# A change to a kernel

A Trainium2 kernel in raw Bass. Each change is traced through the code before it is run; then its result is given, and at the end why.

## The inputs

From the reference program:

~~~python
kernel_name = 'mk_perceiver_d1_seqx_r4_3a2d67'
~~~

The reference program's inputs, by name, type and shape:

~~~text
x: float32 [64, 64, 256]
ctx_1024: float32 [64, 256, 256]
L0_xattn_Wq: float32 [256, 256]
L0_xattn_bq: float32 [256]
L0_xattn_Wk: float32 [256, 256]
L0_xattn_bk: float32 [256]
L0_xattn_Wv: float32 [256, 256]
L0_xattn_bv: float32 [256]
L0_xattn_Wo: float32 [256, 256]
L0_xattn_bo: float32 [256]
L0_attn_w_qkv: float32 [256, 768]
L0_attn_b_qkv: float32 [768]
L0_attn_w_out: float32 [256, 256]
L0_attn_b_out: float32 [256]
L0_ffn_w_gate: float32 [1024, 256]
L0_ffn_w_up: float32 [1024, 256]
L0_ffn_w_down: float32 [256, 1024]
~~~

## The kernel

This version passes the check below. Parts that the changes do not touch are left out, as marked.

~~~python
import concourse.bass as bass
from concourse import mybir
from contextlib import ExitStack
F32 = mybir.dt.float32
BF16 = mybir.dt.bfloat16
ALU = mybir.AluOpType
ACT = mybir.ActivationFunctionType
AX = mybir.AxisListType
P = 128
L = 64
S = 256
D = 256
H = 16
E = D // H
KT = D // P
PAIRS = H // 2
INNER = 1024
IT = INNER // P
EPS = 1e-5
ROUND = 12582912.0
def block_kernel(nc, x, ctx_t, wq, bq, wk, bk, wv, bv, wo, bo, w_qkv, b_qk, b_v2, w_out, b_out,
                 w_gate, w_up, w_down, ident, q_mask, q_mask8, o_mask, i_mask, causal, out):
    B = x.shape[0]
    NT = B * L // P
    x_v = x.rearrange("(t b) l d -> t (b l) d", b=2)
# ... lines 26 to 28 left out
    with ctx:
        def sb(name, shape, dt=F32):
            return ctx.enter_context(nc.sbuf_tensor(name, shape, dt))
        def sem(name):
            return ctx.enter_context(nc.semaphore(name))
        bank = [ctx.enter_context(nc.psum_tensor(f"bank{i}", [P, 512], F32)) for i in range(8)]
        id_sb = sb("id_sb", [P, P])
        qm_sb = sb("qm_sb", [P, 4])
        qm8_sb = sb("qm8_sb", [P, 8])
        om_sb = sb("om_sb", [P, 2])
        im_sb = sb("im_sb", [P, 2])
        ca_sb = sb("ca_sb", [P, L])
        minus_half = sb("minus_half", [P, 1])
        wq_sb = sb("wq_sb", [P, KT, D])
        wk_sb = sb("wk_sb", [P, KT, D])
        wv_sb = sb("wv_sb", [P, KT, D])
        wo_sb = sb("wo_sb", [P, KT, D])
        bq_sb = sb("bq_sb", [P, KT])
        bk_sb = sb("bk_sb", [P, KT])
        bv_sb = sb("bv_sb", [P, D])
# ... lines 49 to 59 left out
        xn = sb("xn", [P, D])
        x_sb = sb("x_sb", [P, D])
        c_sb = [sb(f"c_sb{s}", [P, KT, S]) for s in range(2)]
        xnT = sb("xnT", [P, KT, P])
        qT = sb("qT", [P, KT, P])
        qbd = [sb(f"qbd{s}", [P, KT, 4, L]) for s in range(2)]
        kT = sb("kT", [P, KT, S])
        v_sb = [sb(f"v_sb{s}", [P, 2, D]) for s in range(2)]
        nmax = sb("nmax", [P, PAIRS])
        rsum = sb("rsum", [P, PAIRS])
        rinv = sb("rinv", [P, PAIRS])
        probs = sb("probs", [P, PAIRS, S])
        probsT = sb("probsT", [P, PAIRS, 2, P])
        o_half = sb("o_half", [P, KT, L])
        oT = sb("oT", [P, KT, P])
        qkT = [sb(f"qkT{s}", [P, 2 * KT, P]) for s in range(2)]
        qbd8 = [sb(f"qbd8{s}", [P, KT, 8, P]) for s in range(2)]
# ... lines 77 to 112 left out
        const_set = sem("const_set")
        def on_all(b):
            return b.rearrange("(a n) -> a n", a=1).to_broadcast([P, D])
        k_of = lambda w: w.rearrange("(k p) o -> p k o", p=P)
        SET1 = [(wq_sb[:], k_of(wq)), (bq_sb[:], bq), (id_sb[:], ident),
                (wk_sb[:], k_of(wk)), (bk_sb[:], bk), (qm_sb[:], q_mask),
                (wv_sb[:], k_of(wv)), (bv_sb[:], on_all(bv)), (om_sb[:], o_mask),
                (wo_sb[:], k_of(wo)), (bo_sb[:], on_all(bo))]
        SET2 = [(wqkv_sb[:], k_of(w_qkv)), (bqk_sb[:], b_qk),
                (bv2_sb[:], on_all(b_v2)), (wout_sb[:], k_of(w_out)),
# ... lines 123 to 128 left out
        c_in = [sem(f"c_in{s}") for s in range(2)]
# ... lines 130 to 134 left out
        xt_ev = sem("xt_ev")
        q_mm = sem("q_mm")
        q_ev = sem("q_ev")
        qbd_done = sem("qbd_done")
        k_mm = sem("k_mm")
        k_ev = sem("k_ev")
        v_mm = sem("v_mm")
        v_ev = sem("v_ev")
        s_mm = sem("s_mm")
        max_done = sem("max_done")
        exp_done = sem("exp_done")
        inv_done = sem("inv_done")
        norm_done = sem("norm_done")
        t_mm = sem("t_mm")
        pt_dve = sem("pt_dve")
        pt_act = sem("pt_act")
        pv_mm = sem("pv_mm")
        oh_done = sem("oh_done")
        o_ev = sem("o_ev")
        y_mm = sem("y_mm")
        y_ev = sem("y_ev")
        kp, vp, op, mp = bank[0], bank[1], bank[2], bank[3]
        sp = bank[4:8]
        k_ps = kp[:].rearrange("p (m s) -> p m s", m=KT)
        v_ps = vp[:].rearrange("p (m s) -> p m s", m=2)
        o_ps = op[:, 0:KT * P].rearrange("p (m h q) -> p m h q", m=KT, h=2)
        xt_ps = mp[:, 0:D].rearrange("p (k t) -> p k t", k=KT)
        q_ps = mp[:, D:2 * D].rearrange("p (m t) -> p m t", m=KT)
        y_ps = mp[:, 0:D]
        y2_ps = bank[7][:, 0:D]
        rows = lambda g: slice(64 * (g % 2), 64 * (g % 2) + 64)
# ... lines 166 to 172 left out
        def pe_q(pe, t):
            pe.wait_ge(xt_ev, t + 1)
            for m in range(KT):
                for k in range(KT):
                    last = nc.tensor.matmul(q_ps[:, m, :], wq_sb[:, k, m * P:(m + 1) * P],
                                            xnT[:, k, :], start=k == 0, stop=k == KT - 1)
            last.then_inc(q_mm, 1)
        def pe_kv(pe, t, s):
            b = t * 2 + s
            pe.wait_ge(c_in[s], (t + 1) * 16)
            pe.wait_ge(k_ev, b * 2)
            for m in range(KT):
                for k in range(KT):
                    last = nc.tensor.matmul(k_ps[:, m, :], wk_sb[:, k, m * P:(m + 1) * P],
                                            c_sb[s][:, k, :], start=k == 0, stop=k == KT - 1)
            last.then_inc(k_mm, 1)
            pe.wait_ge(v_ev, b)
            for kh in range(2):
                for k in range(KT):
                    last = nc.tensor.matmul(v_ps[:, kh, :], c_sb[s][:, k, kh * P:(kh + 1) * P],
                                            wv_sb[:, k, :], start=k == 0, stop=k == KT - 1)
            last.then_inc(v_mm, 1)
        def pe_scores(pe, t, s):
            b = t * 2 + s
            pe.wait_ge(k_ev, b * 2 + 2)
            pe.wait_ge(qbd_done, b + 1)
            for g in range(4):
                m = g // 2
                for u in range(2):
                    last = nc.tensor.matmul(
                        sp[g][:, u * S:(u + 1) * S],
                        qbd[s][rows(g), m, 2 * u:2 * u + 2, :].rearrange("p a q -> p (a q)"),
                        kT[rows(g), m, :], start=True, stop=True)
                last.then_inc(s_mm, 1)
        def pe_transpose(pe, t, s):
            b = t * 2 + s
            for g in range(4):
                pe.wait_ge(norm_done, b * 4 + g + 1)
                for u in range(2):
                    for kh in range(2):
                        c = (2 * u + kh) * P
                        last = nc.tensor.transpose(sp[g][:, c:c + P],
                                                   probs[:, 2 * g + u, kh * P:(kh + 1) * P], id_sb[:])
                last.then_inc(t_mm, 1)
        def pe_pv(pe, t, s):
            b = t * 2 + s
            pe.wait_ge(v_ev, b + 1)
            pe.wait_ge(o_ev, b)
            for m in range(KT):
                if m == 0:
                    pe.wait_ge(pt_dve, b * 3 + 2)
                else:
                    pe.wait_ge(pt_dve, b * 3 + 3)
                    pe.wait_ge(pt_act, b + 1)
                for kh in range(2):
                    for c in range(4):
                        j = 4 * m + c
                        last = nc.tensor.matmul(op[32 * c:32 * c + 32, m * P:(m + 1) * P],
                                                v_sb[s][:, kh, 32 * j:32 * j + 32],
                                                probsT[:, j, kh, :], start=kh == 0, stop=kh == 1)
            last.then_inc(pv_mm, 1)
        def pe_out(pe, t, last_tile):
            pe.wait_ge(o_ev, t * 2 + 2)
            if not last_tile:
                pe.wait_ge(q_ev, t * 2 + 4)
            for k in range(KT):
                last = nc.tensor.matmul(y_ps, oT[:, k, :], wo_sb[:, k, :],
                                        start=k == 0, stop=k == KT - 1)
            last.then_inc(y_mm, 1)
        def dve_stats(v, t, src, arrived=None):
            if arrived is not None:
                v.wait_ge(arrived[0], arrived[1])
            v.wait_ge(stats_s[0], t * 3)
            v.wait_ge(xn_s[0], t)
            nc.vector.bn_stats(stat[:], src).then_inc(stats_s[0], 1)
            v.drain()
            nc.vector.bn_aggr(mv[:], stat[:]).then_inc(stats_s[0], 1)
            v.wait_ge(stats_s[0], t * 3 + 2)
            v.wait_ge(rstd_s[0], t)
            nc.vector.tensor_scalar(vare[:], mv[:, 1:2], EPS, None, ALU.add).then_inc(stats_s[0], 1)
        stats_s, xn_s, rstd_s = [stats], [xn_done], [rstd_done]
        def dve_xn(v, t, src, free, per_tile=1):
            v.wait_ge(rstd_s[0], t + 1)
            v.wait_ge(free, t * per_tile)
            nc.vector.tensor_scalar(xn[:], src, mv[:, 0:1], rstd[:, 0:1],
                                    ALU.subtract, ALU.mult).then_inc(xn_s[0], 1)
        def dve_v(v, t, s):
            v.wait_ge(v_mm, t * 2 + s + 1)
            nc.vector.tensor_tensor(v_sb[s][:], v_ps, bv_sb[:].unsqueeze(1).to_broadcast([P, 2, D]),
                                    ALU.add).then_inc(v_ev, 1)
        def dve_pt(v, t, s):
            b = t * 2 + s
            for g in range(3):
                v.wait_ge(t_mm, b * 4 + g + 1)
                nc.vector.tensor_copy(probsT[:, 2 * g:2 * g + 2, :, :].rearrange("p a b c -> p (a b c)"),
                                      sp[g][:]).then_inc(pt_dve, 1)
        def dve_o(v, t, s):
            b = t * 2 + s
            v.wait_ge(pv_mm, b + 1)
            v.wait_ge(o_ev, b)
            nc.vector.tensor_scalar(o_half[:], o_ps[:, :, 0, :], om_sb[:, 0:1], None,
                                    ALU.mult).then_inc(oh_done, 1)
            v.wait_ge(oh_done, b + 1)
            nc.vector.scalar_tensor_tensor(oT[:, :, s * L:(s + 1) * L], o_ps[:, :, 1, :],
                                           om_sb[:, 1:2], o_half[:], ALU.mult,
                                           ALU.add).then_inc(o_ev, 1)
        def dve_y(v, t):
            v.wait_ge(y_mm, t + 1)
            v.wait_ge(xb_done, t + 1)
            r = x_all[:, bass.ds(t, 1), :].rearrange("p a d -> p (a d)")
            nc.vector.tensor_tensor(r, y_ps, r, ALU.add).then_inc(y_ev, 1)
        def dve_softmax(v, t, s):
            b = t * 2 + s
            def inverse(g):
                v.wait_ge(exp_done, b * 8 + 2 * g + 2)
                nc.vector.reciprocal(rinv[:, 2 * g:2 * g + 2], rsum[:, 2 * g:2 * g + 2])\
                  .then_inc(inv_done, 1)
            for g in range(4):
                v.wait_ge(s_mm, b * 4 + g + 1)
                nc.vector.tensor_reduce(nmax[:, 2 * g:2 * g + 2],
                                        sp[g][:].rearrange("p (u s) -> p u s", u=2), AX.X, ALU.max,
                                        negate=True).then_inc(max_done, 1)
                if g >= 1:
                    inverse(g - 1)
            inverse(3)
        def act_xt(a, t):
            a.wait_ge(xt_mm, t + 1)
            nc.scalar.activation(xnT[:], xt_ps, ACT.Copy).then_inc(xt_ev, 1)
        def act_q(a, t):
            a.wait_ge(q_mm, t + 1)
            a.wait_ge(qbd_done, t * 2)
            for m in range(KT):
                nc.scalar.activation(qT[:, m, :], q_ps[:, m, :], ACT.Identity,
                                     bias=bq_sb[:, m:m + 1]).then_inc(q_ev, 1)
        def act_k(a, t, s):
            a.wait_ge(k_mm, t * 2 + s + 1)
            for m in range(KT):
                nc.scalar.activation(kT[:, m, :], k_ps[:, m, :], ACT.Identity,
                                     bias=bk_sb[:, m:m + 1]).then_inc(k_ev, 1)
        def act_pt(a, t, s):
            b = t * 2 + s
            a.wait_ge(t_mm, b * 4 + 4)
            nc.scalar.activation(probsT[:, 6:8, :, :].rearrange("p a b c -> p (a b c)"), sp[3][:],
                                 ACT.Copy).then_inc(pt_act, 1)
        def act_exp(a, t, s):
            b = t * 2 + s
            for g in range(4):
                a.wait_ge(max_done, b * 4 + g + 1)
                for u in range(2):
                    j = 2 * g + u
                    nc.scalar.activation(probs[:, j, :], sp[g][:, u * S:(u + 1) * S], ACT.Exp,
                                         bias=nmax[:, j:j + 1],
                                         accum_out=rsum[:, j:j + 1]).then_inc(exp_done, 1)
        def pool_rstd(p, t):
            p.wait_ge(stats_s[0], t * 3 + 3)
            p.wait_ge(xn_s[0], t)
            nc.gpsimd.tensor_tensor(rstd[:], vare[:], minus_half[:], ALU.pow).then_inc(rstd_s[0], 1)
        def pool_xb(p, t):
            p.wait_ge(x_in, (t + 1) * 16)
            nc.gpsimd.tensor_tensor(x_all[:, bass.ds(t, 1), :].rearrange("p a d -> p (a d)"),
                                    x_sb[:], bo_sb[:], ALU.add).then_inc(xb_done, 1)
        def pool_qbd(p, t, s):
            p.wait_ge(q_ev, t * 2 + 2)
            if not isinstance(t, int) or t > 0:
                p.wait_ge(s_mm, t * 8 + 4 * s - 4)
            nc.gpsimd.tensor_tensor(
                qbd[s][:], qT[:, :, s * L:(s + 1) * L].unsqueeze(2).to_broadcast([P, KT, 4, L]),
                qm_sb[:].unsqueeze(1).unsqueeze(3).to_broadcast([P, KT, 4, L]),
                ALU.mult).then_inc(qbd_done, 1)
        def pool_norm(p, t, s):
            b = t * 2 + s
            for g in range(4):
                p.wait_ge(inv_done, b * 4 + g + 1)
                pr = probs[:, 2 * g:2 * g + 2, :]
                nc.gpsimd.tensor_tensor(pr, pr, rinv[:, 2 * g:2 * g + 2].unsqueeze(2)
                                        .to_broadcast([P, 2, S]), ALU.mult).then_inc(norm_done, 1)
        with nc.Block() as block:
            @block.sync
            def _(sp_):
                sp_.dma_start(x_sb[:], x_v[0]).then_inc(x_in, 16)
                sp_.dma_start(c_sb[0][:], c_v[0, 0]).then_inc(c_in[0], 16)
                for dst, src in SET1:
                    sp_.dma_start(dst, src).then_inc(w1_in, 16)
                sp_.dma_start(c_sb[1][:], c_v[0, 1]).then_inc(c_in[1], 16)
                for dst, src in SET2:
                    sp_.dma_start(dst, src).then_inc(w2_in, 16)
                for dst, src in SET3:
                    sp_.dma_start(dst, src).then_inc(w3_in, 16)
                with sp_.Fori(0, NT - 1) as t:
                    sp_.wait_ge(xn_done, t + 1)
                    sp_.wait_ge(xb_done, t + 1)
                    sp_.dma_start(x_sb[:], x_v[bass.ds(t + 1, 1)].rearrange("a p d -> (a p) d"))\
                       .then_inc(x_in, 16)
                    for s in range(2):
                        sp_.wait_ge(v_mm, t * 2 + s + 1)
                        sp_.dma_start(c_sb[s][:], c_v[bass.ds(t + 1, 1), s].rearrange(
                            "a p k s -> (a p) k s")).then_inc(c_in[s], 16)
            @block.tensor
            def _(pe):
                pe.wait_ge(w1_in, 16 * len(SET1))
                pe_xt(pe, 0)
                pe_q(pe, 0)
                pe_kv(pe, 0, 0)
                pe_scores(pe, 0, 0)
                def body(t, last):
                    pe_kv(pe, t, 1)
                    pe_transpose(pe, t, 0)
                    pe_pv(pe, t, 0)
                    if not last:
                        pe_xt(pe, t + 1)
                    pe_scores(pe, t, 1)
                    if not last:
                        pe_q(pe, t + 1)
                        pe_kv(pe, t + 1, 0)
                    pe_transpose(pe, t, 1)
                    pe_pv(pe, t, 1)
                    pe_out(pe, t, last)
                    if not last:
                        pe_scores(pe, t + 1, 0)
                body(0, False)
                with pe.Fori(1, NT - 1) as t:
                    body(t, False)
                body(NT - 1, True)
            @block.vector
            def _(v):
                nc.vector.memset(minus_half[:], -0.5).then_inc(const_set, 1)
                nc.vector.memset(ones[:], 1.0).then_inc(const_set, 1)
                dve_stats(v, 0, x_sb[:], (x_in, 16))
                dve_xn(v, 0, x_sb[:], xt_mm)
                v.wait_ge(w1_in, 16 * len(SET1))
                dve_v(v, 0, 0)
                dve_softmax(v, 0, 0)
                def body(t, last):
                    if not last:
                        dve_stats(v, t + 1, x_sb[:], (x_in, (t + 2) * 16))
                    dve_v(v, t, 1)
                    dve_pt(v, t, 0)
                    dve_o(v, t, 0)
                    if not last:
                        dve_xn(v, t + 1, x_sb[:], xt_mm)
                    dve_softmax(v, t, 1)
                    if not last:
                        dve_v(v, t + 1, 0)
                    dve_pt(v, t, 1)
                    dve_o(v, t, 1)
                    dve_y(v, t)
                    if not last:
                        dve_softmax(v, t + 1, 0)
                body(0, False)
                with v.Fori(1, NT - 1) as t:
                    body(t, False)
                body(NT - 1, True)
            @block.scalar
            def _(a):
                a.wait_ge(w1_in, 16 * len(SET1))
                act_xt(a, 0)
                act_q(a, 0)
                act_k(a, 0, 0)
                act_exp(a, 0, 0)
                def body(t, last):
                    act_k(a, t, 1)
                    act_pt(a, t, 0)
                    if not last:
                        act_xt(a, t + 1)
                    act_exp(a, t, 1)
                    if not last:
                        act_q(a, t + 1)
                        act_k(a, t + 1, 0)
                    act_pt(a, t, 1)
                    if not last:
                        act_exp(a, t + 1, 0)
                body(0, False)
                with a.Fori(1, NT - 1) as t:
                    body(t, False)
                body(NT - 1, True)
            @block.gpsimd
            def _(p):
                p.wait_ge(const_set, 2)
                pool_rstd(p, 0)
                p.wait_ge(w1_in, 16 * len(SET1))
                pool_xb(p, 0)
                pool_qbd(p, 0, 0)
                pool_qbd(p, 0, 1)
                pool_norm(p, 0, 0)
                def body(t, last):
                    if not last:
                        pool_rstd(p, t + 1)
                        pool_xb(p, t + 1)
                    pool_norm(p, t, 1)
                    if not last:
                        pool_qbd(p, t + 1, 0)
                        pool_qbd(p, t + 1, 1)
                        pool_norm(p, t + 1, 0)
                body(0, False)
                with p.Fori(1, NT - 1) as t:
                    body(t, False)
                body(NT - 1, True)
# ... lines 470 to 561 left out
        def dve_softmax2(v, t):
# ... lines 563 to 571 left out
            nc.vector.tensor_tensor(sc[:], sc[:], nmax2[:].unsqueeze(2).to_broadcast([P, 16, L]),
                                    ALU.subtract).then_inc(sub_done, 1)
        def dve_sum2(v, t):
            v.wait_ge(exp2_done, t + 1)
            nc.vector.tensor_reduce(rsum2[:], sc[:], AX.X, ALU.add).then_inc(sum2_done, 1)
            v.wait_ge(sum2_done, t + 1)
            nc.vector.reciprocal(rinv2[:], rsum2[:]).then_inc(inv2_done, 1)
        def dve_o2(v, t):
            v.wait_ge(pv2_mm, t + 1)
            for i in range(2):
                ps = o2_ps[i][:, 0:KT * P].rearrange("p (m h q) -> p m h q", m=KT, h=2)
                v.wait_ge(o2_ev, t * 2 + i)
                nc.vector.tensor_scalar(o_half2[:], ps[:, :, 0, :], om_sb[:, 0:1], None,
                                        ALU.mult).then_inc(oh2_done, 1)
                v.wait_ge(oh2_done, t * 2 + i + 1)
                nc.vector.scalar_tensor_tensor(oT2[:, :, i * L:(i + 1) * L], ps[:, :, 1, :],
                                               om_sb[:, 1:2], o_half2[:], ALU.mult,
                                               ALU.add).then_inc(o2_ev, 1)
        def dve_y2(v, t):
            v.wait_ge(y2_mm, t + 1)
# ... lines 592 to 635 left out
        def pool_xb2(p, t):
            p.wait_ge(xn2_done, t + 1)
            nc.gpsimd.tensor_tensor(at(t), at(t), bout_sb[:], ALU.add).then_inc(xb2_done, 1)
# ... lines 639 to 647 left out
                def body(t, par, ahead2, ahead1):
                    if ahead2:
                        pe_qk(pe, t + 2)
                    pe_transpose2(pe, t)
                    pe_pv2(pe, t, par)
                    if ahead1:
                        pe_scores2(pe, t + 1, 1 - par)
                    if ahead2:
                        pe_v2(pe, t + 2)
                    pe_out2(pe, t)
# ... lines 658 to 674 left out
                def body(t, par, ahead2, ahead1):
                    if ahead2:
                        dve_stats(v, t + 2, at(t + 2))
                        dve_xn(v, t + 2, at(t + 2), xt2_mm)
                        dve_qk(v, t + 2, par)
                    dve_o2(v, t)
                    if ahead1:
                        dve_softmax2(v, t + 1)
                        dve_sum2(v, t + 1)
                    if ahead2:
                        dve_v2(v, t + 2)
                    dve_y2(v, t)
# ... lines 687 to 694 left out
            def _(a):
                a.wait_ge(w2_in, 16 * len(SET2))
                for t in range(2):
                    act_xt2(a, t)
                    act_v2(a, t, t)
                act_exp2(a, 0)
                def body(t, par, ahead2, ahead1):
                    if ahead2:
                        act_xt2(a, t + 2)
                    act_pt2(a, t)
                    if ahead1:
                        act_exp2(a, t + 1)
                    if ahead2:
                        act_v2(a, t + 2, par)
                body(0, 0, True, True)
                body(1, 1, True, True)
                with a.Fori(1, NT // 2 - 1) as n:
                    body(n * 2, 0, True, True)
                    body(n * 2 + 1, 1, True, True)
                body(NT - 2, 0, False, True)
                body(NT - 1, 1, False, False)
            @block.gpsimd
            def _(p):
                p.wait_ge(w2_in, 16 * len(SET2))
                for t in range(2):
                    pool_rstd(p, t)
                    pool_xb2(p, t)
                    pool_qbd8(p, t, t)
                pool_norm2(p, 0)
                def body(t, par, ahead2, ahead1):
                    if ahead2:
                        pool_rstd(p, t + 2)
                        pool_qbd8(p, t + 2, par)
                    if ahead1:
                        pool_norm2(p, t + 1)
                    if ahead2:
                        pool_xb2(p, t + 2)
                body(0, 0, True, True)
                body(1, 1, True, True)
                with p.Fori(1, NT // 2 - 1) as n:
                    body(n * 2, 0, True, True)
                    body(n * 2 + 1, 1, True, True)
                body(NT - 2, 0, False, True)
                body(NT - 1, 1, False, False)
# ... lines 739 to 830 left out
        def round_ht(t, n, eng):
            return nc.vector.tensor_scalar(
                hqT[:, 4 * n:4 * n + 4, :].rearrange("p a b -> p (a b)"), h_ps[n][:],
                ROUND, -ROUND, ALU.add, ALU.add).then_inc(ht_ev, 1)
        def dve_ht(v, t):
            for n in range(2):
# ... lines 837 to 870 left out
        with nc.Block() as block:
            @block.sync
            def _(sp_):
                with sp_.Fori(0, NT // 2) as n:
                    for par in range(2):
                        sp_.wait_ge(fin_done, n * 2 + par + 1)
                        sp_.dma_start(out_v[bass.ds(n * 2 + par, 1)].rearrange("a p d -> (a p) d"),
                                      y_sb[par][:]).then_inc(out_done[par], 16)
                for par in range(2):
                    sp_.wait_ge(out_done[par], 16 * (NT // 2))
            @block.tensor
            def _(pe):
                pe.wait_ge(wabs_done, 3)
                nc.tensor.matmul(ws_ps, ones[:], w_abs[:], start=True, stop=True).then_inc(wsum_mm, 1)
                pe.wait_ge(wq_step, 9)
                pe_gate_up(pe, 0)
                def body(t, ahead):
                    if ahead:
                        pe_gate_up(pe, t + 1)
                    pe_down(pe, t)
                body(0, True)
                with pe.Fori(1, NT - 1) as t:
                    body(t, True)
                body(NT - 1, False)
            @block.vector
            def _(v):
# ... lines 897 to 903 left out
                v.wait_ge(wscale, 1)
                nc.vector.reciprocal(w_scale[:], w_mean[:]).then_inc(wscale, 1)
                v.wait_ge(wscale, 2)
                for i in range(3):
                    nc.vector.tensor_scalar(w_raw[i][:], w_raw[i][:], w_scale[:, i:i + 1], 1.0,
                                            ALU.mult, ALU.min).then_inc(wq_step, 1)
                    v.wait_ge(wq_step, 3 * i + 1)
                    nc.vector.tensor_scalar(w_raw[i][:], w_raw[i][:], -1.0, ROUND,
                                            ALU.max, ALU.add).then_inc(wq_step, 1)
                    v.wait_ge(wq_step, 3 * i + 2)
                    nc.vector.tensor_scalar(wb[i], w_raw[i][:], -ROUND, None,
                                            ALU.add).then_inc(wq_step, 1)
                v.wait_ge(y2_ev, NT)
                dve_stats(v, 0, at(0))
                dve_xn(v, 0, at(0), aq, 7)
                dve_quant_x(v, 0, 0)
                def body(t, par, ahead):
                    if ahead:
                        dve_stats(v, t + 1, at(t + 1))
                        dve_xn(v, t + 1, at(t + 1), aq, 7)
                        dve_quant_x(v, t + 1, 1 - par)
                    dve_hid(v, t, par)
                    dve_hq(v, t)
                    dve_ht(v, t)
                    dve_fin(v, t, par)
# ... lines 929 to 936 left out
            def _(a):
                act_xqt(a, 0)
                def body(t, par, ahead):
                    act_silu(a, t, par)
                    if ahead:
                        act_xqt(a, t + 1)
                    act_scale_h(a, t)
                body(0, 0, True)
                body(1, 1, True)
                with a.Fori(1, NT // 2 - 1) as n:
                    body(n * 2, 0, True)
                    body(n * 2 + 1, 1, True)
                body(NT - 2, 0, True)
                body(NT - 1, 1, False)
            @block.gpsimd
            def _(p):
                pool_rstd(p, 0)
                with p.Fori(1, NT) as t:
                    pool_rstd(p, t)
_NAMES = ["x", "ctx_t", "wq", "bq", "wk", "bk", "wv", "bv", "wo", "bo", "w_qkv", "b_qk", "b_v2", "w_out",
          "b_out", "w_gate", "w_up", "w_down", "ident", "q_mask", "q_mask8", "o_mask", "i_mask",
          "causal"]
def kernel(**inputs):
    import numpy as np
    import concourse.bacc as bacc
# ... lines 962 to 964 left out
    q_mask = (((p // E) % 4)[:, None] == np.arange(4)) * np.float32(E ** -0.5)
    q_mask8 = ((p // E)[:, None] == np.arange(8)) * np.float32(E ** -0.5)
    o_mask = ((p // E) % 2)[:, None] == np.arange(2)
    i_mask = (p // L)[:, None] == np.arange(2)
    big = np.float32(3e38)
    causal = np.where(np.arange(L)[None, :] <= (p % L)[:, None], big, -big)
    per_partition = lambda b: b.reshape(-1, P).T
    laid = [a["x"], a["ctx_1024"].transpose(0, 2, 1), a["L0_xattn_Wq"].T, per_partition(a["L0_xattn_bq"]),
# ... lines 973 to 975 left out
            a["L0_attn_w_out"], a["L0_attn_b_out"], a["L0_ffn_w_gate"].T, a["L0_ffn_w_up"].T,
            a["L0_ffn_w_down"].T, np.eye(P, dtype=np.float32), q_mask.astype(np.float32),
            q_mask8.astype(np.float32), o_mask.astype(np.float32), i_mask.astype(np.float32),
            causal.astype(np.float32)]
    nc = bacc.Bacc("TRN2", target_bir_lowering=False, num_devices=1)
    arrays, args = {}, []
    for name, v in zip(_NAMES, laid):
        v = np.ascontiguousarray(v)
        arrays[f"in_{name}"] = v
        args.append(nc.dram_tensor(f"in_{name}", v.shape, mybir.dt.from_np(v.dtype),
                                   kind="ExternalInput").ap())
    out = nc.dram_tensor("out", a["x"].shape, F32, kind="ExternalOutput").ap()
# ... lines 988 to 991 left out
~~~

## The check

Each version is built for the chip and then run in the instruction-level simulator with its race detector on. The run must end, and the outputs must be finite and agree with the reference within bounds. A version can fail by a data race, a semaphore race, a deadlock, NaN or inf, wrong values, a read of memory that it has not written, or a refusal by the build. The simulator fills memory that was never written with NaN and refuses most reads of bytes that still belong to an earlier tile. The race detector takes semaphore waits and drains, with what follows from them, as order. Queue order serves between TensorE's matmuls and transposes, except in the row-tile case below; on another engine it does not order a compute instruction's write after an earlier compute instruction's read, whatever the distance. It also counts as data races, when nothing orders them, two engines on one PSUM bank and 32-partition quadrant, reads included; two matmuls from different row tiles of one tiling mode into one bank and quadrant; and two Pool instructions in which different Q7 cores both read or both write the same 16 partitions, the cores being counted from each operand's start partition. A wait on an engine's compute instruction covers its earlier compute instructions. Most reads of SBUF or PSUM bytes last written under another tensor's name are refused, padding included.

## Change 1, to the kernel above

~~~diff
--- before.py
+++ after.py
@@ -3,6 +3,7 @@
 from contextlib import ExitStack
 F32 = mybir.dt.float32
 BF16 = mybir.dt.bfloat16
+F32R = mybir.dt.float32r
 ALU = mybir.AluOpType
 ACT = mybir.ActivationFunctionType
 AX = mybir.AxisListType
@@ -19,7 +20,7 @@
 EPS = 1e-5
 ROUND = 12582912.0
 def block_kernel(nc, x, ctx_t, wq, bq, wk, bk, wv, bv, wo, bo, w_qkv, b_qk, b_v2, w_out, b_out,
-                 w_gate, w_up, w_down, ident, q_mask, q_mask8, o_mask, i_mask, causal, out):
+                 w_gate, w_up, w_down, ident, q_mask, q_mask8, o_mask, i_mask, h_mask, causal, out):
     B = x.shape[0]
     NT = B * L // P
     x_v = x.rearrange("(t b) l d -> t (b l) d", b=2)
@@ -37,11 +38,14 @@
         qm8_sb = sb("qm8_sb", [P, 8])
         om_sb = sb("om_sb", [P, 2])
         im_sb = sb("im_sb", [P, 2])
+        hm_sb = sb("hm_sb", [P, 2 * E])
         ca_sb = sb("ca_sb", [P, L])
         minus_half = sb("minus_half", [P, 1])
         wq_sb = sb("wq_sb", [P, KT, D])
         wk_sb = sb("wk_sb", [P, KT, D])
         wv_sb = sb("wv_sb", [P, KT, D])
+        wkh, wkl = sb("wkh", [P, KT, D], F32R), sb("wkl", [P, KT, D], F32R)
+        wvh, wvl = sb("wvh", [P, KT, D], F32R), sb("wvl", [P, KT, D], F32R)
         wo_sb = sb("wo_sb", [P, KT, D])
         bq_sb = sb("bq_sb", [P, KT])
         bk_sb = sb("bk_sb", [P, KT])
@@ -60,17 +64,22 @@
         xn = sb("xn", [P, D])
         x_sb = sb("x_sb", [P, D])
         c_sb = [sb(f"c_sb{s}", [P, KT, S]) for s in range(2)]
+        ch = [sb(f"ch{s}", [P, KT, S], F32R) for s in range(2)]
+        cl = [sb(f"cl{s}", [P, KT, S], F32R) for s in range(2)]
         xnT = sb("xnT", [P, KT, P])
-        qT = sb("qT", [P, KT, P])
-        qbd = [sb(f"qbd{s}", [P, KT, 4, L]) for s in range(2)]
-        kT = sb("kT", [P, KT, S])
+        qh, ql = sb("qh", [P, KT, P], F32R), sb("ql", [P, KT, P], F32R)
+        qbh = [sb(f"qbh{s}", [P, KT, 4, L], F32R) for s in range(2)]
+        qbl = [sb(f"qbl{s}", [P, KT, 4, L], F32R) for s in range(2)]
+        kh_sb, kl_sb = sb("kh_sb", [P, KT, S], F32R), sb("kl_sb", [P, KT, S], F32R)
         v_sb = [sb(f"v_sb{s}", [P, 2, D]) for s in range(2)]
         nmax = sb("nmax", [P, PAIRS])
         rsum = sb("rsum", [P, PAIRS])
         rinv = sb("rinv", [P, PAIRS])
         probs = sb("probs", [P, PAIRS, S])
         probsT = sb("probsT", [P, PAIRS, 2, P])
-        o_half = sb("o_half", [P, KT, L])
+        rm = sb("rm", [P, KT, P])
+        r_sb = sb("r_sb", [P, KT, 2, L])
+        o_prod = sb("o_prod", [P, KT, 2, L])
         oT = sb("oT", [P, KT, P])
         qkT = [sb(f"qkT{s}", [P, 2 * KT, P]) for s in range(2)]
         qbd8 = [sb(f"qbd8{s}", [P, KT, 8, P]) for s in range(2)]
@@ -116,7 +125,7 @@
         k_of = lambda w: w.rearrange("(k p) o -> p k o", p=P)
         SET1 = [(wq_sb[:], k_of(wq)), (bq_sb[:], bq), (id_sb[:], ident),
                 (wk_sb[:], k_of(wk)), (bk_sb[:], bk), (qm_sb[:], q_mask),
-                (wv_sb[:], k_of(wv)), (bv_sb[:], on_all(bv)), (om_sb[:], o_mask),
+                (wv_sb[:], k_of(wv)), (bv_sb[:], on_all(bv)), (om_sb[:], o_mask), (hm_sb[:], h_mask),
                 (wo_sb[:], k_of(wo)), (bo_sb[:], on_all(bo))]
         SET2 = [(wqkv_sb[:], k_of(w_qkv)), (bqk_sb[:], b_qk),
                 (bv2_sb[:], on_all(b_v2)), (wout_sb[:], k_of(w_out)),
@@ -135,21 +144,28 @@
         xt_ev = sem("xt_ev")
         q_mm = sem("q_mm")
         q_ev = sem("q_ev")
+        ql_ev = sem("ql_ev")
         qbd_done = sem("qbd_done")
+        ch_done = sem("ch_done")
+        cl_done = sem("cl_done")
         k_mm = sem("k_mm")
         k_ev = sem("k_ev")
+        kl_ev = sem("kl_ev")
+        w_split = sem("w_split")
         v_mm = sem("v_mm")
         v_ev = sem("v_ev")
         s_mm = sem("s_mm")
         max_done = sem("max_done")
         exp_done = sem("exp_done")
         inv_done = sem("inv_done")
-        norm_done = sem("norm_done")
+        rm_done = sem("rm_done")
+        r_mm = sem("r_mm")
+        r_ev = sem("r_ev")
         t_mm = sem("t_mm")
         pt_dve = sem("pt_dve")
         pt_act = sem("pt_act")
         pv_mm = sem("pv_mm")
-        oh_done = sem("oh_done")
+        op_done = sem("op_done")
         o_ev = sem("o_ev")
         y_mm = sem("y_mm")
         y_ev = sem("y_ev")
@@ -158,6 +174,7 @@
         k_ps = kp[:].rearrange("p (m s) -> p m s", m=KT)
         v_ps = vp[:].rearrange("p (m s) -> p m s", m=2)
         o_ps = op[:, 0:KT * P].rearrange("p (m h q) -> p m h q", m=KT, h=2)
+        r_ps = kp[:, 0:D].rearrange("p (k t) -> p k t", k=KT)
         xt_ps = mp[:, 0:D].rearrange("p (k t) -> p k t", k=KT)
         q_ps = mp[:, D:2 * D].rearrange("p (m t) -> p m t", m=KT)
         y_ps = mp[:, 0:D]
@@ -179,51 +196,63 @@
             last.then_inc(q_mm, 1)
         def pe_kv(pe, t, s):
             b = t * 2 + s
-            pe.wait_ge(c_in[s], (t + 1) * 16)
-            pe.wait_ge(k_ev, b * 2)
-            for m in range(KT):
-                for k in range(KT):
-                    last = nc.tensor.matmul(k_ps[:, m, :], wk_sb[:, k, m * P:(m + 1) * P],
-                                            c_sb[s][:, k, :], start=k == 0, stop=k == KT - 1)
+            pe.wait_ge(ch_done, b + 1)
+            pe.wait_ge(cl_done, b + 1)
+            pe.wait_ge(kl_ev, b * 2)
+            if not isinstance(t, int) or t > 0:
+                pe.wait_ge(r_ev, b - 1)
+            for m in range(KT):
+                cols = slice(m * P, (m + 1) * P)
+                for n, (w, c) in enumerate(((wkh, ch), (wkh, cl), (wkl, ch))):
+                    for k in range(KT):
+                        last = nc.tensor.matmul(k_ps[:, m, :], w[:, k, cols], c[s][:, k, :],
+                                                start=n + k == 0, stop=n == 2 and k == KT - 1)
             last.then_inc(k_mm, 1)
             pe.wait_ge(v_ev, b)
             for kh in range(2):
-                for k in range(KT):
-                    last = nc.tensor.matmul(v_ps[:, kh, :], c_sb[s][:, k, kh * P:(kh + 1) * P],
-                                            wv_sb[:, k, :], start=k == 0, stop=k == KT - 1)
+                keys = slice(kh * P, (kh + 1) * P)
+                for n, (c, w) in enumerate(((ch, wvh), (ch, wvl), (cl, wvh))):
+                    for k in range(KT):
+                        last = nc.tensor.matmul(v_ps[:, kh, :], c[s][:, k, keys], w[:, k, :],
+                                                start=n + k == 0, stop=n == 2 and k == KT - 1)
             last.then_inc(v_mm, 1)
         def pe_scores(pe, t, s):
             b = t * 2 + s
             pe.wait_ge(k_ev, b * 2 + 2)
-            pe.wait_ge(qbd_done, b + 1)
+            pe.wait_ge(kl_ev, b * 2 + 2)
+            pe.wait_ge(qbd_done, b * 2 + 2)
             for g in range(4):
                 m = g // 2
                 for u in range(2):
-                    last = nc.tensor.matmul(
-                        sp[g][:, u * S:(u + 1) * S],
-                        qbd[s][rows(g), m, 2 * u:2 * u + 2, :].rearrange("p a q -> p (a q)"),
-                        kT[rows(g), m, :], start=True, stop=True)
+                    for n, (q, k) in enumerate(((qbh, kh_sb), (qbh, kl_sb), (qbl, kh_sb))):
+                        last = nc.tensor.matmul(
+                            sp[g][:, u * S:(u + 1) * S],
+                            q[s][rows(g), m, 2 * u:2 * u + 2, :].rearrange("p a q -> p (a q)"),
+                            k[rows(g), m, :], start=n == 0, stop=n == 2)
                 last.then_inc(s_mm, 1)
-        def pe_transpose(pe, t, s):
+        def pe_transpose(pe, t, s, last_one=False):
             b = t * 2 + s
             for g in range(4):
-                pe.wait_ge(norm_done, b * 4 + g + 1)
+                pe.wait_ge(exp_done, b * 8 + 2 * g + 2)
                 for u in range(2):
                     for kh in range(2):
                         c = (2 * u + kh) * P
                         last = nc.tensor.transpose(sp[g][:, c:c + P],
                                                    probs[:, 2 * g + u, kh * P:(kh + 1) * P], id_sb[:])
                 last.then_inc(t_mm, 1)
+            pe.wait_ge(rm_done, b + 1)
+            if not last_one:
+                pe.wait_ge(kl_ev, b * 2 + 4)
+            for m in range(KT):
+                last = nc.tensor.transpose(r_ps[:, m, :], rm[:, m, :], id_sb[:])
+            last.then_inc(r_mm, 1)
         def pe_pv(pe, t, s):
             b = t * 2 + s
             pe.wait_ge(v_ev, b + 1)
             pe.wait_ge(o_ev, b)
             for m in range(KT):
-                if m == 0:
-                    pe.wait_ge(pt_dve, b * 3 + 2)
-                else:
-                    pe.wait_ge(pt_dve, b * 3 + 3)
-                    pe.wait_ge(pt_act, b + 1)
+                pe.wait_ge(pt_dve, b * 2 + m + 1)
+                pe.wait_ge(pt_act, b * 2 + m + 1)
                 for kh in range(2):
                     for c in range(4):
                         j = 4 * m + c
@@ -234,7 +263,7 @@
         def pe_out(pe, t, last_tile):
             pe.wait_ge(o_ev, t * 2 + 2)
             if not last_tile:
-                pe.wait_ge(q_ev, t * 2 + 4)
+                pe.wait_ge(ql_ev, t * 2 + 4)
             for k in range(KT):
                 last = nc.tensor.matmul(y_ps, oT[:, k, :], wo_sb[:, k, :],
                                         start=k == 0, stop=k == KT - 1)
@@ -260,62 +289,87 @@
             v.wait_ge(v_mm, t * 2 + s + 1)
             nc.vector.tensor_tensor(v_sb[s][:], v_ps, bv_sb[:].unsqueeze(1).to_broadcast([P, 2, D]),
                                     ALU.add).then_inc(v_ev, 1)
+        def dve_k(v, t, s):
+            b = t * 2 + s
+            v.wait_ge(k_ev, b * 2 + 2)
+            for m in range(KT):
+                nc.vector.scalar_tensor_tensor(kl_sb[:, m, :], k_ps[:, m, :], bk_sb[:, m:m + 1],
+                                               kh_sb[:, m, :].bitcast(F32), ALU.add,
+                                               ALU.subtract).then_inc(kl_ev, 1)
+        def dve_q(v, t):
+            v.wait_ge(qbd_done, t * 4)
+            v.wait_ge(q_ev, t * 2 + 2)
+            for m in range(KT):
+                nc.vector.scalar_tensor_tensor(ql[:, m, :], q_ps[:, m, :], bq_sb[:, m:m + 1],
+                                               qh[:, m, :].bitcast(F32), ALU.add,
+                                               ALU.subtract).then_inc(ql_ev, 1)
         def dve_pt(v, t, s):
             b = t * 2 + s
-            for g in range(3):
+            for g in (0, 2):
                 v.wait_ge(t_mm, b * 4 + g + 1)
                 nc.vector.tensor_copy(probsT[:, 2 * g:2 * g + 2, :, :].rearrange("p a b c -> p (a b c)"),
                                       sp[g][:]).then_inc(pt_dve, 1)
+        def dve_inverse(v, t, s):
+            b = t * 2 + s
+            v.wait_ge(exp_done, b * 8 + 8)
+            v.wait_ge(rm_done, b)
+            nc.vector.reciprocal(rinv[:], rsum[:]).then_inc(inv_done, 1)
         def dve_o(v, t, s):
             b = t * 2 + s
             v.wait_ge(pv_mm, b + 1)
+            v.wait_ge(r_ev, b + 1)
             v.wait_ge(o_ev, b)
-            nc.vector.tensor_scalar(o_half[:], o_ps[:, :, 0, :], om_sb[:, 0:1], None,
-                                    ALU.mult).then_inc(oh_done, 1)
-            v.wait_ge(oh_done, b + 1)
-            nc.vector.scalar_tensor_tensor(oT[:, :, s * L:(s + 1) * L], o_ps[:, :, 1, :],
-                                           om_sb[:, 1:2], o_half[:], ALU.mult,
-                                           ALU.add).then_inc(o_ev, 1)
+            nc.vector.tensor_tensor(o_prod[:], o_ps, r_sb[:], ALU.mult).then_inc(op_done, 1)
+            v.wait_ge(op_done, b + 1)
+            nc.vector.tensor_tensor(oT[:, :, s * L:(s + 1) * L], o_prod[:, :, 0, :],
+                                    o_prod[:, :, 1, :], ALU.add).then_inc(o_ev, 1)
         def dve_y(v, t):
             v.wait_ge(y_mm, t + 1)
             v.wait_ge(xb_done, t + 1)
             r = x_all[:, bass.ds(t, 1), :].rearrange("p a d -> p (a d)")
             nc.vector.tensor_tensor(r, y_ps, r, ALU.add).then_inc(y_ev, 1)
-        def dve_softmax(v, t, s):
-            b = t * 2 + s
-            def inverse(g):
-                v.wait_ge(exp_done, b * 8 + 2 * g + 2)
-                nc.vector.reciprocal(rinv[:, 2 * g:2 * g + 2], rsum[:, 2 * g:2 * g + 2])\
-                  .then_inc(inv_done, 1)
+        def dve_max(v, t, s):
+            b = t * 2 + s
             for g in range(4):
                 v.wait_ge(s_mm, b * 4 + g + 1)
                 nc.vector.tensor_reduce(nmax[:, 2 * g:2 * g + 2],
                                         sp[g][:].rearrange("p (u s) -> p u s", u=2), AX.X, ALU.max,
                                         negate=True).then_inc(max_done, 1)
-                if g >= 1:
-                    inverse(g - 1)
-            inverse(3)
         def act_xt(a, t):
             a.wait_ge(xt_mm, t + 1)
             nc.scalar.activation(xnT[:], xt_ps, ACT.Copy).then_inc(xt_ev, 1)
         def act_q(a, t):
             a.wait_ge(q_mm, t + 1)
-            a.wait_ge(qbd_done, t * 2)
-            for m in range(KT):
-                nc.scalar.activation(qT[:, m, :], q_ps[:, m, :], ACT.Identity,
+            a.wait_ge(qbd_done, t * 4)
+            a.wait_ge(ql_ev, t * 2)
+            for m in range(KT):
+                nc.scalar.activation(qh[:, m, :], q_ps[:, m, :], ACT.Identity,
                                      bias=bq_sb[:, m:m + 1]).then_inc(q_ev, 1)
+        def act_c(a, t, s):
+            a.wait_ge(c_in[s], (t + 1) * 16)
+            if not isinstance(t, int) or t > 0:
+                a.wait_ge(v_mm, t * 2 + s - 1)
+            nc.scalar.activation(ch[s][:], c_sb[s][:], ACT.Copy).then_inc(ch_done, 1)
         def act_k(a, t, s):
             a.wait_ge(k_mm, t * 2 + s + 1)
             for m in range(KT):
-                nc.scalar.activation(kT[:, m, :], k_ps[:, m, :], ACT.Identity,
+                nc.scalar.activation(kh_sb[:, m, :], k_ps[:, m, :], ACT.Identity,
                                      bias=bk_sb[:, m:m + 1]).then_inc(k_ev, 1)
         def act_pt(a, t, s):
             b = t * 2 + s
-            a.wait_ge(t_mm, b * 4 + 4)
-            nc.scalar.activation(probsT[:, 6:8, :, :].rearrange("p a b c -> p (a b c)"), sp[3][:],
-                                 ACT.Copy).then_inc(pt_act, 1)
+            for g in (1, 3):
+                a.wait_ge(t_mm, b * 4 + g + 1)
+                nc.scalar.activation(probsT[:, 2 * g:2 * g + 2, :, :].rearrange("p a b c -> p (a b c)"),
+                                     sp[g][:], ACT.Copy).then_inc(pt_act, 1)
+        def act_r(a, t, s):
+            b = t * 2 + s
+            a.wait_ge(r_mm, b + 1)
+            a.wait_ge(op_done, b)
+            nc.scalar.activation(r_sb[:].rearrange("p m h q -> p m (h q)"), r_ps,
+                                 ACT.Copy).then_inc(r_ev, 1)
         def act_exp(a, t, s):
             b = t * 2 + s
+            a.wait_ge(inv_done, b)
             for g in range(4):
                 a.wait_ge(max_done, b * 4 + g + 1)
                 for u in range(2):
@@ -332,20 +386,27 @@
             nc.gpsimd.tensor_tensor(x_all[:, bass.ds(t, 1), :].rearrange("p a d -> p (a d)"),
                                     x_sb[:], bo_sb[:], ALU.add).then_inc(xb_done, 1)
         def pool_qbd(p, t, s):
-            p.wait_ge(q_ev, t * 2 + 2)
             if not isinstance(t, int) or t > 0:
                 p.wait_ge(s_mm, t * 8 + 4 * s - 4)
-            nc.gpsimd.tensor_tensor(
-                qbd[s][:], qT[:, :, s * L:(s + 1) * L].unsqueeze(2).to_broadcast([P, KT, 4, L]),
-                qm_sb[:].unsqueeze(1).unsqueeze(3).to_broadcast([P, KT, 4, L]),
-                ALU.mult).then_inc(qbd_done, 1)
-        def pool_norm(p, t, s):
-            b = t * 2 + s
-            for g in range(4):
-                p.wait_ge(inv_done, b * 4 + g + 1)
-                pr = probs[:, 2 * g:2 * g + 2, :]
-                nc.gpsimd.tensor_tensor(pr, pr, rinv[:, 2 * g:2 * g + 2].unsqueeze(2)
-                                        .to_broadcast([P, 2, S]), ALU.mult).then_inc(norm_done, 1)
+            for q, qb, ready in ((qh, qbh, q_ev), (ql, qbl, ql_ev)):
+                p.wait_ge(ready, t * 2 + 2)
+                nc.gpsimd.tensor_tensor(
+                    qb[s][:], q[:, :, s * L:(s + 1) * L].bitcast(F32).unsqueeze(2)
+                    .to_broadcast([P, KT, 4, L]),
+                    qm_sb[:].unsqueeze(1).unsqueeze(3).to_broadcast([P, KT, 4, L]),
+                    ALU.mult).then_inc(qbd_done, 1)
+        def pool_c(p, t, s):
+            p.wait_ge(ch_done, t * 2 + s + 1)
+            nc.gpsimd.tensor_tensor(cl[s][:], c_sb[s][:], ch[s][:].bitcast(F32),
+                                    ALU.subtract).then_inc(cl_done, 1)
+        def pool_rm(p, t, s):
+            b = t * 2 + s
+            p.wait_ge(inv_done, b + 1)
+            p.wait_ge(r_mm, b)
+            nc.gpsimd.tensor_tensor(rm[:].rearrange("p m (c e) -> p (m c) e", c=4),
+                                    rinv[:].unsqueeze(2).to_broadcast([P, PAIRS, 2 * E]),
+                                    hm_sb[:].unsqueeze(1).to_broadcast([P, PAIRS, 2 * E]),
+                                    ALU.mult).then_inc(rm_done, 1)
         with nc.Block() as block:
             @block.sync
             def _(sp_):
@@ -364,12 +425,14 @@
                     sp_.dma_start(x_sb[:], x_v[bass.ds(t + 1, 1)].rearrange("a p d -> (a p) d"))\
                        .then_inc(x_in, 16)
                     for s in range(2):
-                        sp_.wait_ge(v_mm, t * 2 + s + 1)
+                        sp_.wait_ge(ch_done, t * 2 + s + 1)
+                        sp_.wait_ge(cl_done, t * 2 + s + 1)
                         sp_.dma_start(c_sb[s][:], c_v[bass.ds(t + 1, 1), s].rearrange(
                             "a p k s -> (a p) k s")).then_inc(c_in[s], 16)
             @block.tensor
             def _(pe):
                 pe.wait_ge(w1_in, 16 * len(SET1))
+                pe.wait_ge(w_split, 4)
                 pe_xt(pe, 0)
                 pe_q(pe, 0)
                 pe_kv(pe, 0, 0)
@@ -384,7 +447,7 @@
                     if not last:
                         pe_q(pe, t + 1)
                         pe_kv(pe, t + 1, 0)
-                    pe_transpose(pe, t, 1)
+                    pe_transpose(pe, t, 1, last)
                     pe_pv(pe, t, 1)
                     pe_out(pe, t, last)
                     if not last:
@@ -400,30 +463,45 @@
                 dve_stats(v, 0, x_sb[:], (x_in, 16))
                 dve_xn(v, 0, x_sb[:], xt_mm)
                 v.wait_ge(w1_in, 16 * len(SET1))
+                for n, (w, h, l) in enumerate(((wk_sb, wkh, wkl), (wv_sb, wvh, wvl))):
+                    nc.vector.tensor_copy(h[:], w[:]).then_inc(w_split, 1)
+                    v.wait_ge(w_split, 2 * n + 1)
+                    nc.vector.tensor_tensor(l[:], w[:], h[:].bitcast(F32),
+                                            ALU.subtract).then_inc(w_split, 1)
+                dve_q(v, 0)
+                dve_k(v, 0, 0)
                 dve_v(v, 0, 0)
-                dve_softmax(v, 0, 0)
+                dve_max(v, 0, 0)
                 def body(t, last):
                     if not last:
                         dve_stats(v, t + 1, x_sb[:], (x_in, (t + 2) * 16))
+                    dve_k(v, t, 1)
+                    dve_inverse(v, t, 0)
                     dve_v(v, t, 1)
                     dve_pt(v, t, 0)
                     dve_o(v, t, 0)
                     if not last:
                         dve_xn(v, t + 1, x_sb[:], xt_mm)
-                    dve_softmax(v, t, 1)
+                    dve_max(v, t, 1)
+                    if not last:
+                        dve_q(v, t + 1)
+                        dve_k(v, t + 1, 0)
+                    dve_inverse(v, t, 1)
                     if not last:
                         dve_v(v, t + 1, 0)
                     dve_pt(v, t, 1)
                     dve_o(v, t, 1)
                     dve_y(v, t)
                     if not last:
-                        dve_softmax(v, t + 1, 0)
+                        dve_max(v, t + 1, 0)
                 body(0, False)
                 with v.Fori(1, NT - 1) as t:
                     body(t, False)
                 body(NT - 1, True)
             @block.scalar
             def _(a):
+                act_c(a, 0, 0)
+                act_c(a, 0, 1)
                 a.wait_ge(w1_in, 16 * len(SET1))
                 act_xt(a, 0)
                 act_q(a, 0)
@@ -432,14 +510,18 @@
                 def body(t, last):
                     act_k(a, t, 1)
                     act_pt(a, t, 0)
+                    act_r(a, t, 0)
                     if not last:
                         act_xt(a, t + 1)
+                        act_c(a, t + 1, 0)
                     act_exp(a, t, 1)
                     if not last:
                         act_q(a, t + 1)
                         act_k(a, t + 1, 0)
                     act_pt(a, t, 1)
-                    if not last:
+                    act_r(a, t, 1)
+                    if not last:
+                        act_c(a, t + 1, 1)
                         act_exp(a, t + 1, 0)
                 body(0, False)
                 with a.Fori(1, NT - 1) as t:
@@ -449,20 +531,23 @@
             def _(p):
                 p.wait_ge(const_set, 2)
                 pool_rstd(p, 0)
+                pool_c(p, 0, 0)
+                pool_c(p, 0, 1)
                 p.wait_ge(w1_in, 16 * len(SET1))
                 pool_xb(p, 0)
                 pool_qbd(p, 0, 0)
                 pool_qbd(p, 0, 1)
-                pool_norm(p, 0, 0)
                 def body(t, last):
+                    pool_rm(p, t, 0)
                     if not last:
                         pool_rstd(p, t + 1)
                         pool_xb(p, t + 1)
-                    pool_norm(p, t, 1)
-                    if not last:
+                        pool_c(p, t + 1, 0)
                         pool_qbd(p, t + 1, 0)
+                    pool_rm(p, t, 1)
+                    if not last:
+                        pool_c(p, t + 1, 1)
                         pool_qbd(p, t + 1, 1)
-                        pool_norm(p, t + 1, 0)
                 body(0, False)
                 with p.Fori(1, NT - 1) as t:
                     body(t, False)
@@ -955,7 +1040,7 @@
                     pool_rstd(p, t)
 _NAMES = ["x", "ctx_t", "wq", "bq", "wk", "bk", "wv", "bv", "wo", "bo", "w_qkv", "b_qk", "b_v2", "w_out",
           "b_out", "w_gate", "w_up", "w_down", "ident", "q_mask", "q_mask8", "o_mask", "i_mask",
-          "causal"]
+          "h_mask", "causal"]
 def kernel(**inputs):
     import numpy as np
     import concourse.bacc as bacc
@@ -966,6 +1051,7 @@
     q_mask8 = ((p // E)[:, None] == np.arange(8)) * np.float32(E ** -0.5)
     o_mask = ((p // E) % 2)[:, None] == np.arange(2)
     i_mask = (p // L)[:, None] == np.arange(2)
+    h_mask = (p // L)[:, None] == (np.arange(2 * E) // E)[None, :]
     big = np.float32(3e38)
     causal = np.where(np.arange(L)[None, :] <= (p % L)[:, None], big, -big)
     per_partition = lambda b: b.reshape(-1, P).T
@@ -976,6 +1062,7 @@
             a["L0_attn_w_out"], a["L0_attn_b_out"], a["L0_ffn_w_gate"].T, a["L0_ffn_w_up"].T,
             a["L0_ffn_w_down"].T, np.eye(P, dtype=np.float32), q_mask.astype(np.float32),
             q_mask8.astype(np.float32), o_mask.astype(np.float32), i_mask.astype(np.float32),
+            h_mask.astype(np.float32),
             causal.astype(np.float32)]
     nc = bacc.Bacc("TRN2", target_bir_lowering=False, num_devices=1)
     arrays, args = {}, []
~~~

### Trace

1. Hunks in order, with b = 2t + s.
- New `F32R`, input `h_mask`, `hm_sb` [128, 32] added to SET1.
- New F32R tiles `wkh/wkl/wvh/wvl`, `ch/cl[s]`, `qh/ql`, `qbh/qbl[s]`, `kh_sb/kl_sb`; new fp32 `rm`, `r_sb`, `o_prod`; `qT`, `qbd`, `kT`, `o_half` removed.
- New semaphores `ql_ev, ch_done, cl_done, kl_ev, w_split, rm_done, r_mm, r_ev, op_done`; `norm_done`, `oh_done` removed.
- `r_ps` = bank 0, columns 0:256, shared with `k_ps`.
- `pe_kv`, `pe_scores`: three-term hi/lo matmuls. `pe_transpose`: waits on `exp_done`, adds transposes of `rm`. `pe_pv`, `pe_out`: new waits.
- New `dve_k`, `dve_q`, `dve_inverse`, `dve_max`; `dve_pt` takes g 0, 2; `dve_o` multiplies by `r_sb`.
- New `act_c`, `act_r`; `act_pt` takes g 1, 3; `act_exp` waits on `inv_done`.
- `pool_qbd` runs two instructions; new `pool_c`, `pool_rm`; `pool_norm` removed.
- Sync reload of `c_sb` waits on `ch_done`, `cl_done`; engine bodies reordered.

2. Names and legality. Lines 77 to 112 and the later blocks are partly left out, so a space total cannot be formed; growth is about 28 KiB per partition. PSUM readers are VectorE and ScalarE only, and each `scalar_tensor_tensor` and the `o_prod` product has one PSUM input. All F32R tiles are written by engines, not by DMA. The score matmuls use float32r on 64 rows starting at partition 0 or 64, with 128 output partitions. Whether the build accepts this, or a Pool write of F32R, the Trainium skill does not say; this stays open.

3. Bank 0. Is any pair unordered?
- `act_k` then `dve_k`: `v.wait_ge(k_ev, b * 2 + 2)` covers both reads.
- `rm` transposes of b overwrite K of b+1, which `pe_kv` issued earlier. `pe.wait_ge(kl_ev, b * 2 + 4)`: for b=0 that is 4, reached after `dve_k(0,1)`. For the final b the flag skips the wait, and `pe_scores` of that b already waited for `kl_ev` at 2b+2.
- `act_r(b)` waits for `r_mm` b+1, which follows those `dve_k` reads.
- `pe_kv(b)` waits for `r_ev` b−1, the read by `act_r(b−2)`. PE order is kv(1), tr(0), kv(2), tr(1), kv(3), so the last r written before kv(b) belongs to b−2. For kv(2) the value is 1. For t=0 no r exists yet.
- tr(b) against `act_r(b−1)`: kv(b+1) precedes it and waited for `r_ev` b. For the final b there is no kv(b+1), but `exp_done` 8b+2 comes from `act_exp(t,1)`, queued after `act_r(t,0)`, and a wait covers earlier instructions. Bank 0 is ordered.

4. Bank 3 (`xt_ps`, `q_ps`, `y_ps`). `dve_q` waits for `q_ev` 2t+2, after `act_q`. `pe_out(t)` waits for `ql_ev` 2t+4, the end of `dve_q(t+1)`. `pe_q(t+1)` waits for `xt_ev`. `pe_xt(t+1)` has unseen waits, but it follows `pe_pv(t,0)`, whose `pt_dve` wait covers `dve_y(t−1)` and `dve_q(t)`. `dve_y(t)` waits for `y_mm`, which follows `act_q(t+1)` through `ql_ev`. No collision found.

5. Score banks 4 to 7. With `norm_done` removed, tr(b) group g waits for `exp_done` 8b+2g+2; that exp waited for `max_done`, so both readers of `sp[g]` are done. `pe_pv` m=0 waits for `pt_dve` and `pt_act` at 2b+1 (g 0, 1, pairs 0 to 3) and m=1 at 2b+2. `pe_scores(b+1)` follows `pe_pv(b)` in both parities, so the copies out are finished before the overwrite. Consecutive g use different row tiles into different banks.

6. `probs`, `nmax`, `rsum`, `rinv`. exp(b+1) waits for `max_done`, then `s_mm` of b+1, which covers tr(b) reading `probs`. `dve_max(b+1)` follows `s_mm`, then tr(b), then `exp_done` 8b+8, so `nmax` is free. `a.wait_ge(inv_done, b)` frees `rsum`. `dve_inverse` waits for `rm_done` b before writing `rinv`; `pool_rm` waits for `r_mm` b before writing `rm`. `probsT` writes wait for `t_mm` of b, after pv(b−1).

7. `r_sb`, `o_prod`, `oT`. `act_r` waits for `op_done` b, the previous product's read. `dve_o` waits for `o_ev` b before rewriting `o_prod`. `pe_pv` waits for `o_ev` b before rewriting bank 2. `oT` is rewritten after `pv_mm`, which follows `pe_out(t−1)` in PE order.

8. Split buffers.
- `act_c(b)` waits for `v_mm` b−1, which is kv(b−2), the last PE reader of `ch[s]`; that kv waited for `cl_done`, so `pool_c(b−2)`'s read is covered. `pool_c(b)` inherits this through `ch_done`.
- The sync reload waits for both readers of `c_sb[s]`. Increment order on ScalarE and Pool is (0,0), (0,1), (1,0), (1,1), matching b+1.
- `kh_sb`, `kl_sb`: kv(b) follows scores(b−1) in PE order and waited for `kl_ev` 2b, so `k_mm` orders the rewrite.
- `qh`, `ql`: `qbd_done` 4t counts all four Pool instructions of tile t−1; `ql_ev` 2t covers `dve_q`'s read of `qh`.
- `qbh[s]`: `s_mm` 8t+4s−4 = 4(b−1) is the end of scores(b−2). `pe_scores` needs 2b+2: 2, 4, 6, matching Pool order.
- `w_split`: VectorE alone increments; waits at 1 and 3, PE waits at 4.

9. Deadlock, body 0. kv(1) needs `kl_ev` 2, done in the prologue. tr(0) needs `rm_done` 1: `dve_inverse(0)` follows `dve_stats(1)` and `dve_k(0,1)`. `x_in` 32 needs only `xn_done` 1 and `xb_done` 1. Then pt, `act_r(0)`, pv(0), `dve_o(0)` run. `act_c(1,0)` needs `c_in[0]` 32, issued after `cl_done` 1. scores(1) needs `qbd_done` 4 from the prologue. kv(2) needs `cl_done` 3: Pool passes `pool_rstd(1)` and `pool_xb(1)` first, both satisfied. `act_q(1)` comes after `act_exp(0,1)`, fed by `dve_max(0,1)`. `pool_qbd(1,0)` blocks for `ql_ev` 4 ahead of `pool_rm(0,1)`; `dve_q(1)` precedes `dve_inverse(0,1)` and needs only `q_ev` 4. tr(1) then gets `rm_done` 2 and `kl_ev` 6 from `dve_k(1,0)`. `pool_c(1,1)` needs `ch_done` 4 after `act_r(0,1)`; `pool_qbd(1,1)` follows, and scores(2) needs only `qbd_done` 6. Sync trip 1 waits for `ch_done` 4, reached independently. The last body drops the lookahead calls together with their waits. No cycle.

10. Values. `probs[p, j, :]` has p = 64h + q for head h of pair j. `rm[p, j, e']` = `rinv[p, j]` where p//64 = e'//16, with j = 4m + c. The transpose gives `r_ps[32c + e', m, 64h + q]` = rinv of (h, q, j) where h = e'//16, else 0. `o_ps[32c + e', m, h, q]` has the same layout, so the product masks and normalises, and the sum over h equals the old result. The V bias survives because the normalised weights sum to 1. The hi/lo sums drop only lo×lo. Each group has `start` on its first matmul alone, and groups within a bank and quadrant run in sequence; a later `start` clears bits but leaves data. K of b+1 is consumed before the transposes overwrite it.

11. Weighing. No race, cycle or layout error was found. The riskiest new access is the `rm` transpose into bank 0, closed by `pe.wait_ge(kl_ev, b * 2 + 4)` and `pe.wait_ge(r_ev, b - 1)`. The residual risks are a build refusal over float32r operands or space, and rounding. The forecast is a pass.

Verdict before the run: it passes the check (chance of passing: 72 in 100).

### Result

The version passed the check.

## Why change 1 passed

A near version failed with a data race:

~~~text
PsumBankConflict: PSUM bank conflict (core 0): DVE READ(bank3) and the earlier Activation READ(bank3) both use PSUM bank 3, partitions 0-31, and nothing orders them: the earlier instruction is Activation instruction #5 and engine DVE is only synchronized with Activation instructions through #4.
Prior Instruction I-1157 : ACT Activation out=[dt.float32r@qh_set+128:[[256, 128], [1, 128]]] in=[dt.float32@bank3_set+384:[[512, 128], [1, 128]], dt.float32@bq_sb_set+1:[[2, 128], [1, 1]], 1, 0] func=ActivationFunctionType.Identity  update:S[q_ev]++1
[cut]
~~~

From that version to this one:

~~~diff
--- before.py
+++ after.py
@@ -292,6 +292,6 @@
         def dve_k(v, t, s):
             b = t * 2 + s
-            for m in range(KT):
-                v.wait_ge(k_ev, b * 2 + m + 1)
+            v.wait_ge(k_ev, b * 2 + 2)
+            for m in range(KT):
                 nc.vector.scalar_tensor_tensor(kl_sb[:, m, :], k_ps[:, m, :], bk_sb[:, m:m + 1],
                                                kh_sb[:, m, :].bitcast(F32), ALU.add,
@@ -299,6 +299,6 @@
         def dve_q(v, t):
             v.wait_ge(qbd_done, t * 4)
-            for m in range(KT):
-                v.wait_ge(q_ev, t * 2 + m + 1)
+            v.wait_ge(q_ev, t * 2 + 2)
+            for m in range(KT):
                 nc.vector.scalar_tensor_tensor(ql[:, m, :], q_ps[:, m, :], bq_sb[:, m:m + 1],
                                                qh[:, m, :].bitcast(F32), ALU.add,
~~~

The hi/lo split gives two PSUM views a second reading engine. `act_q` and `dve_q` both read `q_ps` in bank 3, and `act_k` and `dve_k` both read `k_ps` in bank 0. In the original kernel only ScalarE read these views.

The rule comes from the check and the message, and the Trainium skill, "PSUM — Partial Sum Buffer", agrees. Two engines on one bank and quadrant collide, even read against read and on disjoint columns.

The near version waited per slice, `v.wait_ge(q_ev, t * 2 + m + 1)`. That orders the data in `qh[:, 0, :]`, but at t=0, m=0 the value is 1. VectorE could therefore read bank 3 while ScalarE still read slice m=1. The message names that ScalarE instruction:
- `bank3_set+384` is D + P = 256 + 128.
- `qh_set+128` and `bq_sb_set+1` both point to m=1.
- It is Activation #5, after two `act_c`, `act_xt` and the m=0 activation, which is #4.

The VectorE side is cut from the message and is likely `dve_q` at m=0.

`v.wait_ge(q_ev, t * 2 + 2)` before the loop holds VectorE until both activations finish. `v.wait_ge(k_ev, b * 2 + 2)` does the same for bank 0; that conflict was not run on its own. The simulator pass settles nothing about float32r on the chip.

The trace in hindsight. Steps 3 and 4 decided it by checking the `k_ev` and `q_ev` waits. Step 11 ranked the `rm` transpose riskiest; the near run broke at step 4's `q_ev` wait.

False steps, none changing the outcome:
- Step 2, "about 28 KiB": net growth is 26,240 bytes, 25.6 KiB.
- Step 9, `dve_q(1)` "needs only `q_ev` 4": it also waits for `qbd_done` 4, met in the prologue.
- Step 9, scores(2) "needs only `qbd_done` 6": it also waits for `k_ev` 6 and `kl_ev` 6.

Step 4 noted the unseen waits of `pe_xt` but closed on printed lines. The result settles the doubts over float32r operands, space and rounding, for this build and simulator.

To carry over. When a change adds a second engine reading a PSUM result, check that its wait covers all of the first engine's reads of that bank and quadrant, not only the slice whose data it needs.
